# A change to a kernel

A Trainium2 kernel in raw Bass. Each change is traced through the code before it is run; then its result is given, and at the end why.

## The inputs

The reference program's inputs, by name, type and shape:

~~~text
x: float32 [8, 64, 256]
ctx_1024: float32 [8, 1601, 256]
fside_1xSxS2_0: float32 [1, 64, 1601]
L0_xattn_W1: float32 [256, 256]
L0_xattn_b1: float32 [256]
L0_xattn_W2: float32 [256, 256]
L0_xattn_b2: float32 [256]
L0_attn_Wq: float32 [256, 256]
L0_attn_Wk: float32 [256, 256]
L0_attn_Wv: float32 [256, 256]
L0_attn_Wb: float32 [16, 256]
L0_attn_Wo: float32 [256, 256]
L0_attn_conv_q: float32 [256, 4]
L0_attn_conv_k: float32 [256, 4]
L0_attn_conv_v: float32 [256, 4]
L0_attn_o_norm_w: float32 [16]
L0_ffn_gate_w: float32 [16, 256]
L0_ffn_expert_bias: float32 [16]
L0_ffn_w_gate: float32 [16, 256, 256]
L0_ffn_w_up: float32 [16, 256, 256]
L0_ffn_w_down: float32 [16, 256, 256]
L0_ffn_shared_gate_w: float32 [256, 256]
L0_ffn_shared_up_w: float32 [256, 256]
L0_ffn_shared_down_w: float32 [256, 256]
L1_xattn_w_sim: float32 [768]
L1_xattn_b_sim: float32 [1]
L1_xattn_W_qv: float32 [1024, 256]
L1_xattn_b_qv: float32 [256]
L1_attn_Wq: float32 [256, 256]
L1_attn_bq: float32 [256]
L1_attn_Wk: float32 [256, 256]
L1_attn_bk: float32 [256]
L1_attn_Wv: float32 [256, 256]
L1_attn_bv: float32 [256]
L1_attn_Wo: float32 [256, 256]
L1_attn_bo: float32 [256]
L1_ffn_Wr: float32 [8, 256]
L1_ffn_br: float32 [8]
L1_ffn_W1: float32 [8, 1024, 256]
L1_ffn_b1: float32 [8, 1024]
L1_ffn_W2: float32 [8, 256, 1024]
L1_ffn_b2: float32 [8, 256]
~~~

## The kernel

This version passes the check below. Parts that the changes do not touch are left out, as marked.

~~~python
from contextlib import ExitStack
import concourse.bass as bass
from concourse import mybir
F32 = mybir.dt.float32
F32R = mybir.dt.float32r
ALU = mybir.AluOpType
ACT = mybir.ActivationFunctionType
AX = mybir.AxisListType
P = 128
B, S, D = 8, 64, 256
T = B * S
NT = T // P
DC = D // P
KEYS = 1601
KT = -(-KEYS // P)
BANK = 512
KB4 = -(-KEYS // BANK)
H, HD = 16, 16
HC = H // DC
TAPS = 4
E0 = 16
E1, F1 = 8, 1024
FC = F1 // P
OVER = (T - 1) // P
NB = E1 + OVER
# ... lines 26 to 33 left out
C_B1, C_B2, C_CONV, C_ON, C_S1, C_S2, C_S3, C_BQ, C_BK, C_F1 = 0, 2, 4, 28, 30, 32, 34, 36, 38, 40
NCOLS = C_F1 + E1 * FC
XCOLS = C_F1 + NB * FC
# ... lines 37 to 47 left out
def perceiver(nc, x_in, ctx_n, ctx_t, mask_in, w_small, cols_in, rows_in, narrow_in, wqv_in,
              w_ffn0, w_ffn1, b2_in, out, stages):
    with ExitStack() as ctx:
        def sb(name, shape):
            return ctx.enter_context(nc.sbuf_tensor(name, shape, F32))
        def sem(name):
            return ctx.enter_context(nc.semaphore(name))
        X = sb("X", [P, NT, D])
        XN = sb("XN", [P, NT, D])
        XT = sb("XT", [P, DC, T])
# ... lines 58 to 67 left out
        further = ctx.enter_context(nc.sbuf_tensor("further", [1, OVER], mybir.dt.int32))
        stats = sb("stats", [P, NT, 6])
        mv = sb("mv", [P, NT, 2])
        std = sb("std", [P, NT])
# ... lines 72 to 78 stand in the diff
        scratch = nc.dram_tensor("scratch", [2, B, D, S], F32, kind="Internal").ap()
        scratch_beta = nc.dram_tensor("scratch_beta", [B, H, S], F32, kind="Internal").ap()
        def cut(at, *shape):
            n = 1
            for m in shape:
                n *= m
            v = big[:, at:at + n]
            if len(shape) == 2:
                v = v.rearrange("p (a b) -> p a b", a=shape[0])
# ... lines 88 to 98 stand in the diff
        maskP = cut(0, KEYS)
        prob = [cut(1601, KEYS), cut(3202, KEYS)]
        probT = [cut(4804, KT, P), cut(6468, KT, P)]
        QT = cut(8132, DC, T)
# ... lines 103 to 105 left out
        F3, F4 = cut(9156, DC, T), cut(10180, DC, T)
        HQT = cut(11204, DC, T)
# ... lines 108 to 132 left out
        betaT = big[0:H, 11784:11784 + T]
        qsq = cut(11784, DC, T)
        QM = cut(12808, DC * HC // 2, P)
        AT = [cut(3072, H, S), cut(4096, H, S), cut(1024, H, S),
              XN[:].rearrange("p i c -> p (i c)").rearrange("p (h t) -> p h t", h=H)]
# ... lines 138 to 140 left out
        OTr = cut(0, DC, T)
# ... lines 142 to 144 left out
        WG_L = [parts(f"WG_L{r}", 1024 * r, 2, DC, D) for r in range(2)]
        WD_L = [parts(f"WD_L{r}", 2048 + 512 * r, DC, D) for r in range(2)]
        WG_H = [parts(f"WG_H{r}", 3072 + 1024 * r, 2, DC, D) for r in range(2)]
        WD_H = [parts(f"WD_H{r}", 5120 + 512 * r, DC, D) for r in range(2)]
        G = cut(6144, DC, T)
# ... lines 150 to 153 left out
        HT_H = [parts(f"HT_H{r}", 7552 + 1024 * r, DC, T) for r in range(2)]
        HT_L = [parts(f"HT_L{r}", 9600 + 1024 * r, DC, T) for r in range(2)]
        XT_H, XT_L = parts("XT_H", 11648, DC, T), parts("XT_L", 12672, DC, T)
        KM = [cut(0, HC, T), cut(4096, HC, T)]
        QTT = cut(8192, DC, T)
# ... lines 159 to 163 left out
        bkm = cut(13856, HC)
        XD = cut(11264, DC, B, 2 * S)
# ... lines 166 to 175 stand in the diff
        posrow = cut(4736, T)
        diag = cut(5248, NT, P)
        rank, over = cut(5760, NT, E1), cut(5792, NT, E1)
        more, ostart, oend, shift = cut(5824, E1), cut(5832, E1), cut(5840, E1), cut(5848, E1)
        gt3 = cut(5856, E1, OVER)
        low_more = cut(5888, E1, E1)
# ... lines 182 to 190 stand in the diff
            for m in shape:
                n *= m
            v = ctx_nf[:, at:at + n]
            return v.rearrange("p (a b) -> p a b", a=shape[0]) if len(shape) == 2 else v
        before = room(2048, P)
# ... lines 196 to 202 stand in the diff
        order = room(2592, OVER, E1)
        jump = room(2616, E1)
# ... lines 205 to 210 stand in the diff
        ld_cn = [sem(f"ld_cn{r}") for r in range(2)]
        ld_wg = [sem(f"ld_wg{r}") for r in range(2)]
        ld_wd = [sem(f"ld_wd{r}") for r in range(2)]
        ld_we = [sem(f"ld_we{r}") for r in range(2)]
# ... lines 215 to 217 left out
        ln_stat, ln_std, ln_xn, ln_tr, ln_xt = (sem(n) for n in ("ln_stat", "ln_std", "ln_xn", "ln_tr", "ln_xt"))
# ... lines 219 to 241 left out
        gt_ready, gt_act, route_done = sem("gt_ready"), sem("gt_act"), sem("route_done")
# ... lines 243 to 245 left out
            sem(n) for n in ("x_high", "x_low", "wg_high", "wg_low", "wd_high", "wd_low", "h_high", "h_low"))
        f_ready, relu_a, relu_v, y1_ready, y1_taken = (
# ... lines 248 to 253 stand in the diff
        at_ready, at_a = sem("at_ready"), sem("at_a")
        ao_ready, aon_ready, aot_ready, aoc_ready, ay_ready, ay_taken = (
# ... lines 256 to 260 left out
        def turned_context(engine, fills):
            for f in fills:
                if (f % 2 == 0) != (engine is nc.scalar):
# ... lines 264 to 272 left out
                if engine is nc.scalar:
                    nc.scalar.activation(dst, src, ACT.Copy).then_inc(emptied_a, 1)
                else:
                    nc.vector.tensor_copy(dst, src).then_inc(emptied_v, 1)
        def column(at):
            return cols[:, at:at + 1] if isinstance(at, int) else cols[:, bass.ds(at, 1)]
        def bcast(v, shape):
            return v.rearrange("p (n o) -> p n o", o=1).to_broadcast(shape)
        def bcast_mid(v, shape):
            return v.rearrange("p (o n) -> p o n", o=1).to_broadcast(shape)
        @block.sync
        def _(sp):
# ... lines 285 to 321 left out
            if stages > 2:
                sp.wait_ge(xa_done, 2)
                def weights0(e, r, src):
                    if not isinstance(e, int) or e > 1:
# ... lines 326 to 344 left out
            if stages > 5:
                def weights(b, src):
                    r = b % 2
                    sp.dma_start(WE1[r], src[:, 0:2048].rearrange("p (c n) -> p c n", c=DC)).then_inc(ld_we[r], 16)
                    sp.dma_start(WE2[r], src[:, 2048:4096].rearrange("p (c n) -> p c n", c=FC)).then_inc(ld_we[r], 16)
# ... lines 350 to 352 left out
                with sp.Fori(1, E1 // 2) as g:
                    for r in range(2):
                        sp.wait_ge(y1_ready, 2 * g + (r - 1))
                        src = w_ffn1[bass.ds(2 * g + r, 1)].rearrange("e p n -> p (e n)")
                        sp.dma_start(WE1[r], src[:, 0:2048].rearrange("p (c n) -> p c n", c=DC)).then_inc(ld_we[r], 16)
                        sp.dma_start(WE2[r], src[:, 2048:4096].rearrange("p (c n) -> p c n", c=FC)).then_inc(ld_we[r], 16)
# ... lines 359 to 367 left out
        def _(pool):
            n = [0]
            def chain(ins):
                n[0] += 1
                ins.then_inc(pol, 1)
                pool.wait_ge(pol, n[0])
# ... lines 374 to 385 left out
            if stages > 1:
# ... lines 387 to 394 left out
                with pool.Fori(0, S // UNROLL) as g:
                    for r in range(UNROLL):
# ... lines 397 to 400 left out
                        pool.tensor_tensor(one[:, :, HD + 1], u, nega1[:, bass.ds(t + 1, 1)].to_broadcast([P, HD]),
                                           ALU.mult).then_inc(tok_p, 1)
                        pool.tensor_tensor(outer[r % 2], bcast(u, [P, HD, HD]),
                                           KN[:, bass.ds(t, 1)].to_broadcast([P, HD, HD]), ALU.mult).then_inc(tok_p, 1)
                        pool.tensor_tensor(two[:, :, HD + 2], u, nega2[:, bass.ds(t + 2, 1)].to_broadcast([P, HD]),
                                           ALU.mult).then_inc(tok_p, 1)
                        pool.tensor_copy(two[:, :, HD], VB[:, bass.ds(t + 2, 1)].rearrange(
                            "p o m -> p (o m)")).then_inc(tok_p, 1)
            if stages > 2:
                def low_gate(e, r):
                    pool.wait_ge(wg_high, e + 1)
                    pool.tensor_tensor(WG_L[r], WG[r], WG_H[r].bitcast(F32), ALU.subtract).then_inc(wg_low, 1)
                def low_down(e, r):
                    pool.wait_ge(wd_high, e + 1)
                    pool.tensor_tensor(WD_L[r], WD[r], WD_H[r].bitcast(F32), ALU.subtract).then_inc(wd_low, 1)
                low_gate(0, 0)
                low_gate(1, 1)
                with pool.Fori(0, E0 // 2 - 1) as g:
# ... lines 419 to 431 left out
            if stages > 5:
                def count(v, pattern, base=0, channel_multiplier=0):
                    pool.iota(v, pattern=pattern, base=base, channel_multiplier=channel_multiplier,
                              allow_small_or_imprecise_dtypes=True).then_inc(room_made, 1)
# ... lines 436 to 439 left out
                pool.affine_select(out=lower, in_=lower, compare_op=ALU.is_gt, fill=0.0, base=0,
                                   pattern=[[1, E1], [-1, E1]], channel_multiplier=0).then_inc(room_made, 1)
# ... lines 442 to 452 stand in the diff
            def chain(ins):
                n[0] += 1
                ins.then_inc(sca, 1)
                act.wait_ge(sca, n[0])
# ... lines 457 to 461 left out
            def deviation(k, func=None):
# ... lines 463 to 465 left out
                if func is not None:
# ... lines 467 to 470 left out
            def turned_norm(k):
                act.wait_ge(ln_tr, 2 * k + 1)
                act.activation(XT[:, 0], ps[:, 6], ACT.Copy).then_inc(ln_xt, 1)
            def cross(s):
# ... lines 475 to 482 left out
                for p in range(NT):
                    n = NT * s + p
                    for g in range(4):
                        act.wait_ge(pt_ready, 4 * n + g + 1)
                        w = min(4, KT - 4 * g)
                        for j in range(w):
                            k = keys_of(4 * g + j, P)
                            if j == 0 or k < P:
                                full = [i for i in range(w) if keys_of(4 * g + i, P) == P]
                                if j == 0 and full:
                                    last = act.activation(probT[p % 2][:, 4 * g:4 * g + len(full)],
                                                          ps[:, 4 + g % 2, 0:P * len(full)].rearrange(
                                                              "p (a b) -> p a b", b=P), ACT.Copy)
                                if k < P:
                                    last = act.activation(probT[p % 2][0:k, 4 * g + j],
                                                          ps[0:k, 4 + g % 2, P * j:P * (j + 1)], ACT.Copy)
# ... lines 499 to 501 left out
                    elif s:
                        act.wait_ge(small_v, 1)
                        act.activation(batt[0:NT], batt[0:NT], ACT.Exp).then_inc(small_a, 1)
                    if s:
                        act.wait_ge(on_ready, p + 1)
                        q = P * PAIR[n]
                        act.activation(HQT[:, :, q:q + P], ps[:, 7, 0:D].rearrange("p (c q) -> p c q", c=DC),
                                       ACT.Copy).then_inc(on_taken, 1)
            deviation(0, ACT.Exp)
            act.wait_ge(pj_ready, 1)
            act.activation(W21[:, 0], ps[:, 0, 0:D], ACT.Copy).then_inc(pj_a, 1)
            turned_norm(0)
            act.wait_ge(pj_ready, 2)
            act.activation(WFOLD[:, 0], ps[:, 2, 0:D], ACT.Copy).then_inc(pj_a, 1)
# ... lines 516 to 519 left out
            if stages > 1:
# ... lines 521 to 555 left out
                def keep(g):
                    for half in range(2):
                        n8 = UNROLL // 2 * half
                        act.wait_ge(tok, STEPS_V * (UNROLL * g + n8 + UNROLL // 2 - 1) + 4)
                        act.activation(U[:, UNROLL * g + n8:UNROLL * g + n8 + UNROLL // 2],
                                       uu[:, n8:n8 + UNROLL // 2], ACT.Copy).then_inc(u_kept, 1)
                def keys_queries(k):
# ... lines 563 to 572 left out
                    for m in range(DC):
                        h = HC * m + HC // 2 * part
                        act.activation(AT[i][:, h:h + HC // 2],
                                       ps[:, 7, 256 * m:256 * (m + 1)].rearrange("p (h t) -> p h t", t=S),
                                       ACT.Copy).then_inc(kq_taken, 1)
                def turned_u(rows_of, k):
                    act.activation(UT[rows_of].rearrange("p i (h m) -> p m i h", m=HD)[:, 8 * k:8 * (k + 1)],
                                   ps[rows_of, k].rearrange("p (m i h) -> p m i h", m=8, i=NT),
                                   ACT.Copy).then_inc(ut_taken, 1)
# ... lines 582 to 602 left out
                act.activation(OTr[:, 0], ps[:, 4], ACT.Copy, scale=cols[:, C_ON:C_ON + 1]).then_inc(ot_taken, 1)
            if stages > 2:
                norm(2, ACT.Sigmoid)
                act.wait_ge(ln_xt, 6)
                act.activation(XT_H, XT[:], ACT.Copy).then_inc(x_high, 1)
                def high_gate(r, loaded):
                    act.wait_ge(ld_wg[r], loaded)
                    act.activation(WG_H[r], WG[r], ACT.Copy).then_inc(wg_high, 1)
                def hidden(e, r, loaded):
# ... lines 612 to 616 left out
                    for m in range(DC):
                        act.wait_ge(h0_done, 2 * e + (m + 1))
                        act.activation(HT_H[r][:, m], G[:, m], ACT.Copy).then_inc(h_high, 1)
                    act.wait_ge(ld_wd[r], loaded)
                    act.activation(WD_H[r], WD[r], ACT.Copy).then_inc(wd_high, 1)
# ... lines 622 to 625 left out
                with act.Fori(0, E0 // 2 - 1) as g:
# ... lines 627 to 636 left out
            if stages > 4:
# ... lines 638 to 650 left out
                def turned_result(i):
# ... lines 652 to 654 left out
                    act.activation(OAT, ps[:, 5, 0:D].rearrange("p (a b) -> p a b", b=P), ACT.Copy).then_inc(aoc_ready, 1)
                weights_of(0)
                for i in range(NT):
                    for k in range(2):
                        act.wait_ge(at_ready, 2 * i + k + 1)
                        act.activation(PAT[i % 2][:, 4 * k:4 * k + 4], ps[:, 2 + k].rearrange("p (a b) -> p a b", b=P),
                                       ACT.Copy).then_inc(at_a, 1)
                    if i:
                        turned_result(i - 1)
                    if i + 1 < NT:
                        weights_of(i + 1)
# ... lines 666 to 673 stand in the diff
                            f = 4 * k + i
# ... lines 675 to 696 stand in the diff
            def chain(ins):
                n[0] += 1
                ins.then_inc(vec, 1)
                dve.wait_ge(vec, n[0])
# ... lines 701 to 706 left out
            def normalize(k):
# ... lines 708 to 716 left out
                for i in range(NT):
                    dve.tensor_scalar(XN[:, i], X[:, i], mv[:, i, 0:1], std[:, i:i + 1], ALU.subtract,
                                      ALU.mult).then_inc(ln_xn, 1)
# ... lines 720 to 723 left out
            def cross(s, row_weights=None):
                def scores(p):
# ... lines 726 to 729 left out
                    for j in range(KB4):
# ... lines 731 to 733 left out
                        at = slice(BANK * j, BANK * j + w)
                        dve.wait_ge(sc_ready, KB4 * k + j + 1)
                        if s == 0:
                            dve.scalar_tensor_tensor(prob[p % 2][:, at], ps[:, j, 0:w], crow[:, i:i + 1], maskP[:, at],
                                                     ALU.add, ALU.add).then_inc(sc_taken, 1)
                        else:
                            dve.tensor_scalar(prob[p % 2][:, at], ps[:, j, 0:w], crow[:, i:i + 1], None,
                                              ALU.add).then_inc(sc_taken, 1)
# ... lines 742 to 744 left out
                def finish(p):
# ... lines 746 to 750 left out
                    if s == 0:
                        dve.scalar_tensor_tensor(X[:, i], ps[:, 6, 0:D], rec[:, p:p + 1], X[:, i],
                                                 ALU.mult, ALU.add).then_inc(pv_taken, 1)
# ... lines 754 to 758 left out
                for p in range(NT):
                    if p + 1 < NT:
                        scores(p + 1)
                    elif s:
# ... lines 763 to 784 left out
            dve.tensor_scalar(QT[:, 1], ps[:, 1], SCALE, hscaled[:, 1:2], ALU.mult, ALU.add).then_inc(pj_v, 1)
# ... lines 786 to 790 left out
            if stages > 1:
# ... lines 792 to 834 left out
                def recur(first, end):
                    with dve.Fori(first, end) as g:
                        for r in range(UNROLL):
# ... lines 838 to 842 left out
                            dve.tensor_tensor(state[(r + 1) % 2], state[r % 2], outer[(r + 1) % 2],
                                              ALU.add).then_inc(tok, 1)
# ... lines 845 to 853 left out
                def scale_u(part):
                    t = slice(S // 2 * part, S // 2 * (part + 1))
                    dve.wait_ge(u_kept, S // UNROLL * (part + 1) + 1)
                    dve.tensor_tensor(U[:, t], U[:, t], bcast(nk[:, t], [P, S // 2, HD]), ALU.mult).then_inc(un_ready, 1)
# ... lines 858 to 900 left out
            if stages > 2:
                norm(2)
                dve.wait_ge(x_high, 1)
                dve.tensor_tensor(XT_L, XT[:], XT_H.bitcast(F32), ALU.subtract).then_inc(x_low, 1)
# ... lines 905 to 916 left out
                def split(e, r):
# ... lines 918 to 920 left out
                    for m in range(DC):
                        dve.wait_ge(h_high, 2 * e + (m + 1))
                        dve.tensor_tensor(HT_L[r][:, m], G[:, m], HT_H[r][:, m].bitcast(F32),
                                          ALU.subtract).then_inc(h_low, 1)
                def weigh(e, two_e):
                    for i in range(NT):
# ... lines 927 to 929 left out
                        dve.scalar_tensor_tensor(X[:, i], ps[:, 4 + i // 2, D * (i % 2):D * (i % 2 + 1)], w, X[:, i],
                                                 ALU.mult, ALU.add).then_inc(y0_taken, 1)
# ... lines 932 to 944 left out
            if stages > 3:
                norm(3)
                dve.wait_ge(ln_xt, 8)
                for c in range(DC):
                    dve.tensor_scalar(QT[:, c], XT[:, c], cols[:, C_S3 + c:C_S3 + c + 1],
                                      cols[:, C_S2 + c:C_S2 + c + 1], ALU.mult, ALU.add).then_inc(pj_v, 1)
# ... lines 951 to 955 left out
                def row_weights():
# ... lines 957 to 959 left out
                    dve.tensor_tensor(battv[0:NT], pm, bcast(bsum[0:NT], [NT, 2, S]), ALU.subtract).then_inc(small_v, 1)
# ... lines 961 to 973 left out
                for c in range(DC):
                    dve.tensor_tensor(F4[:, c].rearrange("p (b t) -> p b t", b=B),
                                      XT[:, c].rearrange("p (b t) -> p b t", b=B),
                                      bcast(hcb[:, c], [P, B, S]), ALU.mult).then_inc(bt_ready, 1)
                for i in range(NT):
                    dve.wait_ge(small_pe, 4 + i)
                    chain(dve.tensor_tensor(X[:, i], ps[:, 3 + i, 0:D], X[:, i], ALU.add))
                dve.sem_inc(xa_done, 1)
            if stages > 4:
# ... lines 983 to 985 left out
                for i in range(NT):
                    chain(dve.tensor_tensor(X[:, i], X[:, i], rows[:, R_BO:R_BO + D], ALU.add))
                chain(dve.memset(VM, 0.0))
                dve.wait_ge(qk_ready, DC + 2)
                for h in range(HC):
                    dve.tensor_scalar(KM[1][:, h], ps[:, 3], cols[:, C_BK + 1:C_BK + 2],
                                      headmask[:, h:h + 1], ALU.add, ALU.mult).then_inc(k_v, 1)
                for b in range(B):
                    dve.wait_ge(v_ready, b + 1)
                    for half in range(2):
# ... lines 996 to 998 left out
                        dve.tensor_tensor(VM[q, b, :, HD * half:HD * (half + 1)], src, bias, ALU.add).then_inc(v_taken, 1)
                def scaled(i):
# ... lines 1001 to 1003 left out
                    dve.tensor_tensor(PA[i % 2], sc, bcast(am, [P, H, S]), ALU.subtract).then_inc(sub_done, 1)
                def weighted(i):
# ... lines 1006 to 1012 left out
                    dve.tensor_tensor(ON.rearrange("p (h m) -> p h m", h=H),
                                      ps[:, 4, 0:D].rearrange("p (h m) -> p h m", h=H),
                                      bcast(asum, [P, H, HD]), ALU.mult).then_inc(aon_ready, 1)
                def add(i):
                    dve.wait_ge(ay_ready, i + 1)
                    dve.tensor_tensor(X[:, i], ps[:, 6, 0:D], X[:, i], ALU.add).then_inc(ay_taken, 1)
                scaled(0)
                for i in range(NT):
# ... lines 1021 to 1024 left out
                    if i:
                        add(i - 1)
                add(NT - 1)
                dve.wait_ge(ay_taken, NT)
                dve.sem_inc(xa_done, 1)
            if stages > 5:
                norm(5)
                dve.wait_ge(gt_ready, 2)
                chain(dve.tensor_tensor(lg, ps[:, 4, 0:NT * E1].rearrange("p (a b) -> p a b", a=NT),
                                        bcast_mid(rows[:, R_BR:R_BR + E1], [P, NT, E1]), ALU.add))
                chain(dve.reduce_max(lmax, lg, axis=AX.X))
                chain(dve.tensor_tensor(eq, lg, bcast(lmax, [P, NT, E1]), ALU.is_equal))
                chain(dve.tensor_tensor(eq, eq, index[:], ALU.mult))
# ... lines 1038 to 1043 stand in the diff
                total = ps[:, 4, 96:96 + E1]
                chain(dve.tensor_tensor(gt3, bcast(total, [P, E1, OVER]), full, ALU.is_gt))
                chain(dve.reduce_sum(more, gt3, axis=AX.X))
                chain(dve.tensor_tensor(low_more, bcast_mid(more, [P, E1, E1]), lower, ALU.mult))
                chain(dve.reduce_sum(ostart, low_more, axis=AX.X))
                for ins in (dve.scalar_tensor_tensor(shift, ostart, float(P), jump, ALU.mult, ALU.add),
                            dve.tensor_tensor(oend, ostart, more, ALU.add),
                            dve.tensor_scalar(over, ranks, float(P), None, ALU.is_ge)):
                    ins.then_inc(vec, 1)
                    n[0] += 1
                chain(dve.tensor_tensor(rank, ranks, bcast_mid(own_block, [P, NT, E1]), ALU.add))
                chain(dve.tensor_tensor(over, over, bcast_mid(shift, [P, NT, E1]), ALU.mult))
# ... lines 1056 to 1074 stand in the diff
                dve.tensor_copy(further[:], oexp[0:1]).then_inc(further_ready, 1)
# ... lines 1076 to 1097 stand in the diff
                for j in range(OVER):
                    chain(dve.tensor_tensor(obias, cols[:, C_F1:NCOLS].rearrange("p (e f) -> p f e", e=E1),
                                            bcast_mid(osel[:, j], [P, FC, E1]), ALU.mult))
                    at = NCOLS + FC * j
# ... lines 1102 to 1111 stand in the diff
                                            X[:, i:i + 2].rearrange("p a b -> p (a b)"), ALU.add))
                dve.sem_inc(xa_done, 1)
        @block.tensor
        def _(pe):
            pe.wait_ge(consts, 5)
            def norm(k, wait=True):
                for c in range(DC):
                    for i in range(NT):
                        if c == 0:
                            pe.wait_ge(ln_xn, NT * k + i + 1)
                        last = pe.transpose(ps[:, 6 + c, P * i:P * (i + 1)], XN[:, i, P * c:P * (c + 1)], ident[:])
# ... lines 1123 to 1236 left out
            for i in range(NT):
                terms_of = [(XT[:, c, P * i:P * (i + 1)], hcol[:, c:c + 1]) for c in range(DC)]
# ... lines 1239 to 1245 left out
            if stages > 1:
# ... lines 1247 to 1257 left out
                for i in range(NT):
                    for m in range(DC):
                        at = H * i + HC * m
# ... lines 1261 to 1276 left out
                def turn_u(part):
# ... lines 1278 to 1280 left out
                    for m in range(HD):
                        for half in range(2):
                            at = S * half + S // 2 * part
# ... lines 1284 to 1288 left out
                def outputs(part):
                    pe.wait_ge(ut_taken, 4 + 2 * part)
                    for i in range(NT):
                        pe.wait_ge(kq_masked, NT * part + i + 1)
                        for h in range(H):
                            for half in range(2):
                                at = S * half + S // 2 * part
# ... lines 1296 to 1298 left out
                                last = pe.matmul(ps[q, 2 + i // 2, col:col + HD], AT[i][keys, h, S // 2 * part:],
                                                 UT[keys, i, HD * h:HD * (h + 1)],
                                                 start=(part == 0 and i % 2 == 0 and h == 0), stop=(part == 1),
                                                 skip_group_check=True)
# ... lines 1303 to 1366 left out
            if stages > 3:
# ... lines 1368 to 1388 left out
                for c in range(DC):
                    for i in range(NT):
                        at = B * c + 2 * i
# ... lines 1392 to 1467 left out
            if stages > 5:
                norm(5)
                gates(N_ROUTE, E1, 4)
                pe.wait_ge(route_done, 1)
                pe.wait_ge(room_made, 10)
                for i in range(NT + 1):
                    for k in range(min(i + 1, NT)):
                        at = 64 + E1 * i
                        last = pe.matmul(ps[:, 4, at:at + E1], before if k == i else ones, oh[:, k],
                                         start=(k == 0), stop=(k == min(i, NT - 1)))
                last.then_inc(gt_ready, 1)
# ... lines 1479 to 1520 stand in the diff
                                     start=(i % 2 == 0), stop=False, skip_group_check=True)
                last.then_inc(put_done, 1)
                for i in range(NT):
# ... lines 1524 to 1535 stand in the diff
           L0_attn_Wv, L0_attn_Wb, L0_attn_Wo, L0_attn_conv_q, L0_attn_conv_k, L0_attn_conv_v, L0_attn_o_norm_w,
           L0_ffn_gate_w, L0_ffn_expert_bias, L0_ffn_w_gate, L0_ffn_w_up, L0_ffn_w_down, L0_ffn_shared_gate_w,
# ... lines 1538 to 1544 left out
    def chunked(w):
        w = a(w)
        *lead, r, n = w.shape
# ... lines 1548 to 1550 left out
    def columns(v):
        return a(v).reshape(-1, P).T
# ... lines 1553 to 1556 left out
    arrays = {
        "x": chunked(a(x).reshape(T, D)),
# ... lines 1559 to 1577 left out
        "w_ffn1": np.concatenate([
            chunked(turned(L1_ffn_W1)).reshape(E1, P, DC * F1), chunked(turned(L1_ffn_W2)).reshape(E1, P, FC * D)], axis=2),
# ... lines 1580 to 1583 left out
    args = [nc.dram_tensor(f"in_{k}", v.shape, F32, kind="ExternalInput").ap() for k, v in arrays.items()]
# ... lines 1585 to 1588 left out
~~~

## The check

Each version is built for the chip and then run in the instruction-level simulator with its race detector on. The run must end, and the outputs must be finite and agree with the reference within bounds. A version can fail by a data race, a semaphore race, a deadlock, NaN or inf, wrong values, a read of memory that it has not written, or a refusal by the build. The simulator fills memory that was never written with NaN and refuses most reads of bytes that still belong to an earlier tile.

## Change 1, to the kernel above

~~~diff
--- before.py
+++ after.py
@@ -72,7 +72,9 @@
         warm = sb("warm", [P, 1])
         big_at = -(-nc.sbuf_base // 32) * 32
         big = sb("big", [P, 14336])
+        ctx_t_at = -(-nc.sbuf_base // 32) * 32
         CTX_T = sb("CTX_T", [P, 2, 2, DC, KEYS])
+        ctx_n_at = -(-nc.sbuf_base // 32) * 32
         CTX_N = sb("CTX_N", [P, 2, 2, KT, D])
         ps = ctx.enter_context(nc.psum_tensor("ps", [P, 8, BANK], F32))
         psf = ps[:].rearrange("p b n -> p (b n)")
@@ -88,11 +90,13 @@
             elif len(shape) == 3:
                 v = v.rearrange("p (a b c) -> p a b c", a=shape[0], b=shape[1])
             return v
-        def parts(name, at, *shape):
+        def parts(name, at, *shape, room_at=big_at):
             n = 1
             for m in shape:
                 n *= m
-            t = nc.alloc_sbuf_tensor_at(name, [P, n], F32R, offset=big_at + 4 * at)
+            t = nc.alloc_sbuf_tensor_at(name, [P, n], F32R, offset=room_at + 4 * at)
+            if len(shape) == 1:
+                return t[:]
             if len(shape) == 2:
                 return t[:].rearrange("p (a b) -> p a b", a=shape[0])
             return t[:].rearrange("p (a b c) -> p a b c", a=shape[0], b=shape[1])
@@ -166,10 +170,14 @@
         VM = CTX_N[:].rearrange("p a b c k -> p (a b c k)")[:, 0:B * H * HD].rearrange(
             "p (b h m) -> p b h m", b=B, h=HC)
         HF = cut(0, FC, P)
-        XG = [cut(1024, DC, P), cut(1280, DC, P)]
+        XG = cut(1024, DC, 2 * P)
         YB = [cut(1536, D), cut(1792, D)]
-        PG = [cut(2048, NT, P), cut(2560, NT, P)]
-        PS = [cut(3072, T), cut(3584, T)]
+        HF_H, HF_L = parts("HF_H", 2048, FC, P), parts("HF_L", 3072, FC, P)
+        PG = parts("PG", 6272, NT, 2 * P)
+        XN_H, XN_L = parts("XN_H", 7296, NT, D), parts("XN_L", 8320, NT, D)
+        PS = [parts(f"PS{r}", 9344 + 512 * r, T) for r in range(2)]
+        YB_H = [parts(f"YB_H{r}", 10368 + 256 * r, D) for r in range(2)]
+        YB_L = [parts(f"YB_L{r}", 10880 + 256 * r, D) for r in range(2)]
         lg, oh, eq = cut(4096, NT, E1), cut(4128, NT, E1), cut(4160, NT, E1)
         lmax, lmin = cut(4192, NT), cut(4196, NT)
         ohT = big[0:E1, 4200:4200 + T]
@@ -182,9 +190,9 @@
         ended = cut(5952, OVER, E1)
         oexp = cut(5976, OVER)
         pos = cut(5984, NT)
-        posm = cut(6000, NB, NT)
-        osel = cut(6048, OVER, E1)
-        obias = cut(6080, FC, E1)
+        posm = cut(6144, NB + 1, NT)
+        osel = cut(6000, OVER, E1)
+        obias = cut(6024, FC, E1)
         ctx_nf = CTX_N[:].rearrange("p a b c k -> p (a b c k)")
         def room(at, *shape):
             n = 1
@@ -196,7 +204,7 @@
         ones = room(2176, P)
         slots = room(2304, P)
         slotcol = room(2432, NB)
-        first_slot = room(2448, NB, NT)
+        first_slot = room(2624, NB + 1, NT)
         lower = room(2496, E1, E1)
         own_block = room(2560, E1)
         full = room(2568, E1, OVER)
@@ -205,6 +213,8 @@
         ctx_tf = CTX_T[:].rearrange("p a b c k -> p (a b c k)")
         WE1 = [ctx_tf[:, at:at + 2048].rearrange("p (c n) -> p c n", c=DC) for at in (0, 8192)]
         WE2 = [ctx_tf[:, at:at + 2048].rearrange("p (c n) -> p c n", c=FC) for at in (2048, 10240)]
+        WE2_H = [parts(f"WE2_H{r}", 4096 + 2048 * r, FC, D, room_at=ctx_n_at) for r in range(2)]
+        WE2_L = [parts(f"WE2_L{r}", at, FC, D, room_at=ctx_t_at) for r, at in ((0, 2048), (1, 10240))]
         WQV = ctx_tf[:, 4096:6144].rearrange("p (c n) -> p c n", c=2 * NT)
         ld_x, ld_w, ld_mask, ld_rest = sem("ld_x"), sem("ld_w"), sem("ld_mask"), sem("ld_rest")
         ld_ct = [sem(f"ld_ct{r}") for r in range(2)]
@@ -248,6 +258,8 @@
             sem(n) for n in ("f_ready", "relu_a", "relu_v", "y1_ready", "y1_taken"))
         room_made, pg_ready, xg_ready, xg_taken, ps_ready, put_done, further_ready = (
             sem(n) for n in ("room_made", "pg_ready", "xg_ready", "xg_taken", "ps_ready", "put_done", "further_ready"))
+        xn_high, xn_low, we_high, we_low, hf_high_a, hf_low, y1_high, y1_low = (
+            sem(n) for n in ("xn_high", "xn_low", "we_high", "we_low", "hf_high_a", "hf_low", "y1_high", "y1_low"))
         qk_ready, q_taken, k_a, k_v = sem("qk_ready"), sem("q_taken"), sem("k_a"), sem("k_v")
         xd_ready, v_ready, v_taken = sem("xd_ready"), sem("v_ready"), sem("v_taken")
         as_ready, sub_done, pa_ready = sem("as_ready"), sem("sub_done"), sem("pa_ready")
@@ -442,11 +454,18 @@
                 pool.memset(ones, 1.0).then_inc(room_made, 1)
                 count(slots, [[1, P]])
                 count(slotcol, [[P, NB]], channel_multiplier=1)
-                count(first_slot, [[P, NB], [0, NT]])
+                count(first_slot, [[P, NB + 1], [0, NT]])
                 count(own_block, [[P, E1]])
                 count(full, [[0, E1], [P, OVER]], base=P)
                 count(order, [[1, OVER], [0, E1]])
                 count(jump, [[-P, E1]], base=P * (E1 - 1))
+                def low_part(b, r):
+                    pool.wait_ge(we_high, b + 1)
+                    pool.tensor_tensor(WE2_L[r], WE2[r], WE2_H[r].bitcast(F32), ALU.subtract).then_inc(we_low, 1)
+                low_part(0, 0)
+                with pool.Fori(0, NB // 2) as g:
+                    for r in range(2):
+                        low_part(2 * g + (r + 1), 1 - r)
         @block.scalar
         def _(act):
             n = [0]
@@ -666,8 +685,13 @@
                 turned_result(NT - 1)
             if stages > 5:
                 norm(5)
-                act.wait_ge(route_done, 2)
-                def body(b, r):
+                def high_part(r, loaded):
+                    act.wait_ge(ld_we[r], loaded)
+                    act.activation(WE2_H[r], WE2[r], ACT.Copy).then_inc(we_high, 1)
+                def gathered(pair):
+                    act.wait_ge(xg_ready, pair + 1)
+                    act.activation(XG, ps[:, 2].rearrange("p (c q) -> p c q", c=DC), ACT.Copy).then_inc(xg_taken, 1)
+                def body(b, r, pair, loaded):
                     for k in range(2):
                         act.wait_ge(f_ready, 4 * b + (2 * k + 1))
                         for i in range(2):
@@ -675,22 +699,26 @@
                             last = act.activation(HF[:, f], ps[:, 4 * k, P * i:P * (i + 1)], ACT.Relu,
                                                   bias=column(FC * b + (C_F1 + f)))
                         last.then_inc(relu_a, 1)
-                    if not (isinstance(b, int) and b == NB - 1):
-                        act.wait_ge(xg_ready, b + 2)
-                        act.activation(XG[1 - r], ps[:, 2, 0:DC * P].rearrange("p (c q) -> p c q", c=DC),
-                                       ACT.Copy).then_inc(xg_taken, 1)
+                        act.wait_ge(relu_a, 2 * b + (k + 1))
+                        act.activation(HF_H[:, 4 * k:4 * k + 2], HF[:, 4 * k:4 * k + 2], ACT.Copy).then_inc(hf_high_a, 1)
+                    if r == 1:
+                        gathered(pair + 1)
+                    if loaded is not None:
+                        high_part(1 - r, loaded)
                     act.wait_ge(y1_ready, b + 1)
-                    act.activation(YB[r], ps[:, 3, 0:D], ACT.Copy).then_inc(y1_taken, 1)
-                act.wait_ge(xg_ready, 1)
-                act.activation(XG[0], ps[:, 2, 0:DC * P].rearrange("p (c q) -> p c q", c=DC),
-                               ACT.Copy).then_inc(xg_taken, 1)
-                body(0, 0)
+                    act.activation(YB[r], ps[:, 3, 0:D], ACT.Copy)
+                    act.activation(YB_H[r], ps[:, 3, 0:D], ACT.Copy).then_inc(y1_high, 1)
+                act.wait_ge(ln_xn, 6 * NT)
+                act.activation(XN_H, XN[:], ACT.Copy).then_inc(xn_high, 1)
+                high_part(0, 32)
+                gathered(0)
+                body(0, 0, 0, 32)
                 act.wait_ge(ps_ready, 3)
                 with act.Fori(0, E1 // 2) as g:
-                    for r in range(2):
-                        body(2 * g + (r + 1), 1 - r)
-                for b in range(E1 + 1, NB):
-                    body(b, b % 2)
+                    body(2 * g + 1, 1, g, 32 * g + 64)
+                    body(2 * g + 2, 0, g + 1, 32 * g + 64)
+                body(E1 + 1, 1, E1 // 2, 32 * (NB // 2 + 1))
+                body(E1 + 2, 0, E1 // 2 + 1, None)
         @block.vector
         def _(dve):
             n = [0]
@@ -1038,6 +1066,8 @@
                 chain(dve.tensor_reduce(lmin, eq, op=ALU.min, axis=AX.X))
                 chain(dve.tensor_tensor(oh, index[:], bcast(lmin, [P, NT, E1]), ALU.is_equal))
                 dve.sem_inc(route_done, 1)
+                dve.wait_ge(xn_high, 1)
+                dve.tensor_tensor(XN_L, XN[:], XN_H.bitcast(F32), ALU.subtract).then_inc(xn_low, 1)
                 dve.wait_ge(room_made, 10)
                 dve.wait_ge(gt_ready, 3)
                 ranks = ps[:, 4, 64:64 + NT * E1].rearrange("p (a b) -> p a b", a=NT)
@@ -1056,19 +1086,20 @@
                 chain(dve.tensor_tensor(rank, rank, over, ALU.add))
                 chain(dve.tensor_tensor(rank, rank, oh, ALU.mult))
                 chain(dve.reduce_sum(pos, rank, axis=AX.X))
-                chain(dve.tensor_tensor(posm, bcast_mid(pos, [P, NB, NT]), first_slot, ALU.subtract))
-                def gather_map(b, r):
-                    at = posm[:, b] if isinstance(b, int) else posm[:, bass.ds(b, 1)].rearrange("p o n -> p (o n)")
-                    dve.tensor_tensor(PG[r], bcast_mid(slots, [P, NT, P]), bcast(at, [P, NT, P]),
-                                      ALU.is_equal).then_inc(pg_ready, 1)
-                gather_map(0, 0)
+                chain(dve.tensor_tensor(posm, bcast_mid(pos, [P, NB + 1, NT]), first_slot, ALU.subtract))
+                def gather_map(pair):
+                    for half in range(2):
+                        at = (posm[:, 2 * pair + half] if isinstance(pair, int)
+                              else posm[:, bass.ds(2 * pair + half, 1)].rearrange("p o n -> p (o n)"))
+                        dve.tensor_tensor(PG[:, :, P * half:P * (half + 1)], bcast_mid(slots, [P, NT, P]),
+                                          bcast(at, [P, NT, P]), ALU.is_equal).then_inc(pg_ready, 1)
+                gather_map(0)
                 for i in range(NT):
                     chain(dve.tensor_scalar(diag[:, i], ident[:], pos[:, i:i + 1], None, ALU.mult))
                 dve.sem_inc(route_done, 1)
                 dve.wait_ge(gt_ready, 4)
                 chain(dve.tensor_copy(ohT, ps[0:E1, 5]))
                 dve.sem_inc(route_done, 1)
-                gather_map(1, 1)
                 chain(dve.tensor_tensor(ended, bcast_mid(oend, [P, OVER, E1]), order, ALU.is_le))
                 chain(dve.reduce_sum(oexp, ended, axis=AX.X))
                 chain(dve.tensor_scalar(oexp, oexp, float(E1 - 1), None, ALU.min))
@@ -1076,22 +1107,33 @@
                 dve.wait_ge(gt_ready, 5)
                 dve.tensor_copy(posrow, ps[:, 5]).then_inc(ps_ready, 1)
                 dve.wait_ge(ps_ready, 1)
-                def body(b, r):
+                def low_of(k, b, f):
+                    dve.tensor_tensor(HF_L[:, f:f + 2], HF[:, f:f + 2], HF_H[:, f:f + 2].bitcast(F32),
+                                      ALU.subtract).then_inc(hf_low, 1)
+                def body(b, r, pair):
                     for k in range(2):
+                        f0 = 4 * k + 2
                         dve.wait_ge(f_ready, 4 * b + (2 * k + 2))
                         for i in range(2):
-                            f = 4 * k + 2 + i
-                            last = dve.tensor_scalar(HF[:, f], ps[:, 4 * k + 1, P * i:P * (i + 1)],
-                                                     column(FC * b + (C_F1 + f)), 0.0, ALU.add, ALU.max)
+                            last = dve.tensor_scalar(HF[:, f0 + i], ps[:, 4 * k + 1, P * i:P * (i + 1)],
+                                                     column(FC * b + (C_F1 + f0 + i)), 0.0, ALU.add, ALU.max)
                         last.then_inc(relu_v, 1)
+                        dve.wait_ge(hf_high_a, 2 * b + (k + 1))
+                        low_of(k, b, f0 - 2)
+                        dve.wait_ge(relu_v, 4 * b + (2 * k + 1))
+                        dve.tensor_copy(HF_H[:, f0:f0 + 2], HF[:, f0:f0 + 2]).then_inc(relu_v, 1)
+                        dve.wait_ge(relu_v, 4 * b + (2 * k + 2))
+                        low_of(k, b, f0)
                     at = slotcol[:, b:b + 1] if isinstance(b, int) else slotcol[:, bass.ds(b, 1)]
                     if not isinstance(b, int) or b > 1:
                         dve.wait_ge(put_done, b)
                     dve.tensor_scalar(PS[r], posrow, at, None, ALU.is_equal).then_inc(ps_ready, 1)
-                    if not isinstance(b, int) or b + 2 < NB:
-                        dve.wait_ge(xg_ready, b + 1)
-                        gather_map(b + 2, r)
-                body(0, 0)
+                    if r == 0 and not (isinstance(b, int) and b == NB - 1):
+                        dve.wait_ge(xg_ready, pair + 1)
+                        gather_map(pair + 1)
+                    dve.wait_ge(y1_high, b + 1)
+                    dve.tensor_tensor(YB_L[r], YB[r], YB_H[r].bitcast(F32), ALU.subtract).then_inc(y1_low, 1)
+                body(0, 0, 0)
                 chain(dve.tensor_scalar(oexp, oexp, float(-E1), None, ALU.add))
                 chain(dve.tensor_tensor(osel, bcast(oexp, [P, OVER, E1]), bcast_mid(index[:, 0], [P, OVER, E1]),
                                         ALU.is_equal))
@@ -1102,10 +1144,10 @@
                     chain(dve.reduce_sum(cols[:, at:at + FC], obias, axis=AX.X))
                 dve.sem_inc(ps_ready, 1)
                 with dve.Fori(0, E1 // 2) as g:
-                    for r in range(2):
-                        body(2 * g + (r + 1), 1 - r)
-                for b in range(E1 + 1, NB):
-                    body(b, b % 2)
+                    body(2 * g + 1, 1, g)
+                    body(2 * g + 2, 0, g + 1)
+                body(E1 + 1, 1, E1 // 2)
+                body(E1 + 2, 0, E1 // 2 + 1)
                 dve.wait_ge(put_done, NB + 1)
                 for i in range(0, NT, 2):
                     chain(dve.tensor_tensor(X[:, i:i + 2].rearrange("p a b -> p (a b)"), ps[:, 6 + i // 2],
@@ -1479,42 +1521,47 @@
                 for i in range(NT):
                     last = pe.transpose(ps[0:E1, 5, P * i:P * (i + 1)], oh[:, i], ident[:])
                 last.then_inc(gt_ready, 1)
-                def gather(b, r):
-                    pe.wait_ge(pg_ready, b + 1)
+                def gather(pair):
+                    pe.wait_ge(pg_ready, 2 * pair + 2)
                     for c in range(DC):
-                        for i in range(NT):
-                            last = pe.matmul(ps[:, 2, P * c:P * (c + 1)], XN[:, i, P * c:P * (c + 1)], PG[r][:, i],
-                                             start=(i == 0), stop=(i == NT - 1))
+                        terms_of = [(x, i) for i in range(NT) for x in (XN_H, XN_L)]
+                        for k, (x, i) in enumerate(terms_of):
+                            last = pe.matmul(ps[:, 2, 2 * P * c:2 * P * (c + 1)], x[:, i, P * c:P * (c + 1)], PG[:, i],
+                                             start=(k == 0), stop=(k == 2 * NT - 1))
                     last.then_inc(xg_ready, 1)
                 def put(b, r, final):
-                    pe.wait_ge(y1_taken, b + 1)
+                    pe.wait_ge(y1_low, b + 1)
                     pe.wait_ge(ps_ready, b + 2 if isinstance(b, int) and b == 0 else b + 3)
                     for i in range(NT):
-                        last = pe.matmul(ps[:, 6 + i // 2, D * (i % 2):D * (i % 2 + 1)], PS[r][:, P * i:P * (i + 1)],
-                                         YB[r], start=False, stop=final, skip_group_check=True)
+                        for y in (YB_H, YB_L):
+                            last = pe.matmul(ps[:, 6 + i // 2, D * (i % 2):D * (i % 2 + 1)],
+                                             PS[r][:, P * i:P * (i + 1)], y[r],
+                                             start=False, stop=(final and y is YB_L), skip_group_check=True)
                     last.then_inc(put_done, 1)
-                def body(b, r, load):
-                    pe.wait_ge(xg_taken, b + 1)
+                def body(b, r, pair, load):
+                    pe.wait_ge(xg_taken, pair + 1)
                     pe.wait_ge(ld_we[r], load)
                     for k, bank in enumerate((0, 1, 4, 5)):
                         for i in range(2):
                             f = 2 * k + i
                             for c in range(DC):
                                 last = pe.matmul(ps[:, bank, P * i:P * (i + 1)], WE1[r][:, c, P * f:P * (f + 1)],
-                                                 XG[r][:, c], start=(c == 0), stop=(c == DC - 1))
+                                                 XG[:, c, P * r:P * (r + 1)], start=(c == 0), stop=(c == DC - 1))
                         last.then_inc(f_ready, 1)
-                    if not isinstance(b, int) or b + 1 < NB:
-                        gather(b + 1, 1 - r)
+                    if r == 1:
+                        gather(pair + 1)
                     if not isinstance(b, int) or b:
                         put(b - 1, 1 - r, False)
+                    pe.wait_ge(we_low, b + 1)
                     for f in range(FC):
-                        if f % 4 == 0:
-                            pe.wait_ge(relu_a, 2 * b + (f // 4 + 1))
-                        elif f % 4 == 2:
-                            pe.wait_ge(relu_v, 2 * b + (f // 4 + 1))
-                        last = pe.matmul(ps[:, 3, 0:D], HF[:, f], WE2[r][:, f], start=(f == 0), stop=(f == FC - 1))
+                        if f % 2 == 0:
+                            pe.wait_ge(hf_low, 4 * b + (f // 2 + 1))
+                        for k, (h, w) in enumerate(((HF_H, WE2_H), (HF_H, WE2_L), (HF_L, WE2_H))):
+                            last = pe.matmul(ps[:, 3, 0:D], h[:, f], w[r][:, f], start=(f == 0 and k == 0),
+                                             stop=(f == FC - 1 and k == 2))
                     last.then_inc(y1_ready, 1)
-                gather(0, 0)
+                pe.wait_ge(xn_low, 1)
+                gather(0)
                 pe.wait_ge(route_done, 3)
                 for i in range(NT):
                     last = pe.matmul(ps[:, 6 + i // 2, D * (i % 2):D * (i % 2 + 1)], ohT[:, P * i:P * (i + 1)], b2e[:],
@@ -1524,12 +1571,12 @@
                     last = pe.matmul(ps[:, 5, P * i:P * (i + 1)], ones, diag[:, i], start=True, stop=True)
                 last.then_inc(gt_ready, 1)
                 pe.wait_ge(ps_ready, 1)
-                body(0, 0, 32)
+                body(0, 0, 0, 32)
                 with pe.Fori(0, E1 // 2) as g:
-                    for r in range(2):
-                        body(2 * g + (r + 1), 1 - r, 32 * g + 32 * (r + 1))
-                for b in range(E1 + 1, NB):
-                    body(b, b % 2, 32 * (b // 2 + 1))
+                    body(2 * g + 1, 1, g, 32 * g + 32)
+                    body(2 * g + 2, 0, g + 1, 32 * g + 64)
+                body(E1 + 1, 1, E1 // 2, 32 * (E1 // 2 + 1))
+                body(E1 + 2, 0, E1 // 2 + 1, 32 * (E1 // 2 + 2))
                 put(NB - 1, (NB - 1) % 2, True)
 STAGES = 6
 def kernel(x, ctx_1024, fside_1xSxS2_0, L0_xattn_W1, L0_xattn_b1, L0_xattn_W2, L0_xattn_b2, L0_attn_Wq, L0_attn_Wk,
~~~

### Trace

1. Hunks in order.
 - `ctx_t_at` and `ctx_n_at` are taken before CTX_T and CTX_N. `parts` gains `room_at` and a 1-D form.
 - XG becomes one 512-column buffer. New F32R buffers are HF_H/L, PG (pair-wide), XN_H/L, PS, YB_H/L.
 - posm, osel, obias and first_slot move; WE2_H goes in CTX_N and WE2_L in CTX_T.
 - Eight semaphores are added.
 - Pool: first_slot is longer, and `low_part` is new.
 - ACT: `high_part`, `gathered`, HF_H, YB_H, XN_H; `route_done` 2 wait removed.
 - DVE: XN_L, pair maps, HF_L, HF_H for its half, YB_L.
 - PE: `gather(pair)` in bank 2, split `put`, three-term second product in bank 3.

2. Layout of big. OVER=511//128=3, NB=11. HF 0-1024, XG 1024-1536, YB 1536-2048, HF_H 2048-3072, HF_L 3072-4096. Routing buffers start at 4096; pos ends 5988, osel 6000-6024, obias 6024-6088, posm 6144-6192 (12×4). PG 6272-7296, XN_H to 8320, XN_L to 9344, PS to 10368, YB_H to 10880, YB_L to 11392. Nothing printed overlaps, and 14336 is not passed.

3. Layout of the context areas. `room` ends with jump at 2624 and first_slot 2624-2672. WE2_H is 4096-8192 of CTX_N, whose row is 2·2·13·256=13312. WE2_L sits at 2048 and 10240 of CTX_T, exactly on WE2. Is that a clobber? `low_part` computes `WE2[r] - WE2_H[r]` elementwise in place after `we_high`, so ACT has already read the original, and PE now reads only WE2_H and WE2_L. The alias is harmless provided the reload is ordered.

4. Weight reload. SP waits `y1_ready, 2 * g + (r - 1)` for block 2g+r, that is, block 2g+r-2 finished. PE reached that increment after `we_low`, so the Pool write and PE reads are over. The loads of blocks 8-10 are left out. ACT's counts: block 1 has 32; at g=0, block 2 waits ld_we[0]≥64 and block 3 ld_we[1]≥64; at g=3, blocks 8 and 9 wait 160; body 9 waits 32·(5+1)=192 for block 10. Slot 0 loads for 0,2,4,6,8,10 total 192, slot 1 for 1,3,5,7,9 total 160. PE asks 160 for block 9 and 192 for block 10. They agree.

5. WE2_H reuse. ACT in body b writes the other slot for b+1, last read by Pool and PE for b-1. ACT waited `y1_ready` b at the end of body b-1. Closed. Pool visits 0, then 2g+1 slot 1 and 2g+2 slot 0 through 10, eleven visits for eleven `we_high`.

6. Start of the stage. ACT waits `ln_xn, 6 * NT`=24, which is four increments for each of norms 0-5, before XN_H. With the `route_done` wait gone, could XN_H hit live attention buffers? DVE's norm 5 follows `add(NT-1)`, which waited `ay_ready` 4 at the end of PE's attention chain, so reaching 24 orders that PE work. XG and HF are held back by `xg_ready` and `f_ready`. DVE waits `xn_high` before XN_L, PE waits `xn_low` before gather(0). XN is not rewritten in this stage's printed lines.

7. Pair gathering. gather_map(0) raises pg_ready to 2; PE gather(0) waits 2 and raises xg_ready to 1. DVE body 0 waits xg_ready 1 then makes map 1 (pg_ready 4). PE body 1 gathers pair 1 waiting 4, after its reads of XG. ACT body 1 waits xg_ready 2 and then overwrites XG, so PE's earlier reads are finished. At g=3, DVE body 8 has pair 4, waits xg_ready 5 and writes map 5; is xg_ready 5 present? PE body 7 ran gather(4), the fifth. PE body 9 waits pg_ready 12 and runs gather(5); ACT body 9 waits 6. The map reads posm indices 10 and 11, within 12. Index 11 covers slots after 1408 and is unused. DVE body 10 makes no further map.

8. Bank 2: outputs are columns 0-256 and 256-512, 2 KiB. The second group's start clears written-bits but not the first group's data, as the Trainium skill's PSUM page states, and the first group is complete. PE waited `xg_taken, pair + 1` before overwriting. Odd body 1 waits 1, body 2 waits 2, body 10 waits 6; six takes are made.

9. Hidden halves. relu_a rises twice a block, so ACT waits 2b+k+1 before HF_H. DVE's relu_v now rises four times a block: the relu gives 4b+2k+1, the copy 4b+2k+2, both matching its waits. Does anyone still use the old relu_v count? The PE waits are replaced by hf_low. hf_low order is f=0,2,4,6, giving 4b+1 to 4b+4; PE wants 4b+f//2+1. For b=10 the last is 44, equal to 11·4.

10. Same-engine reads of fresh writes: ACT's copy after relu waits relu_a; DVE's copy and subtract wait relu_v. DVE's subtract of ACT's half waits hf_high_a 2b+k+1. Next block's HF, HF_H and HF_L writes: ACT has passed y1_ready b+1, DVE y1_high b+1, both after PE consumed every half. Banks 0,1,4,5 are also drained before PE moves to b+1, since y1 needed all four hf_low.

11. Results. ACT reads bank 3 twice, in FIFO order, with y1_high on the second. DVE waits it and writes YB_L, PE's put waits y1_low. Bank 3 is rewritten by block b+1 only after put(b) in PE order, thus after both ACT reads. YB_H slot reuse: ACT body b waits y1_ready b+1, following put(b-1), beyond put(b-2). DVE YB_L reuse: it waited `put_done, b`, where the bias step is 1 and put(j) gives j+2, so put(b-2) is complete.

12. ps_ready: posrow 1, PS0 2, `sem_inc` 3, block b gives b+3, final 13. Put(0) runs in the loop and waits 3; put(8) waits 11; put(10) waits 13. DVE's final wait is put_done 12, supplied by put(10).

13. Is there a cycle? PE body b needs at put(b-1) y1_low b; that needs DVE's end of body b-1, then ACT's YB, which needs y1_ready b, already issued. ACT's earlier high_part waits on SP, which waits block b-2. In body 9 ACT waits gather(5), issued by PE ahead of put(8) and needing only map 5 from DVE body 8 before its y1_high wait. No arrow returns.

14. Operands. Each changed matmul pair is F32R with F32R, or F32 with F32 for WE1 and XG. Pool touches SBUF only. PG, PS, YB and HF parts are written through F32R views, and the high parts of YB and HF are subtracted through `.bitcast(F32)`, as XT_H is. One-hot maps are exact in a reduced format; high plus low recovers XN and YB; the second product omits only low×low, a tiny term.

15. Forecast: no fault is found. The riskiest access is the in-place WE2_L write beside the reload; `pe.wait_ge(we_low, b + 1)` ahead of y1_ready closes it for the printed loads. Unseen remain the loads of blocks 8-10 and any unlisted tenants of the reused areas. A pass is expected.

Verdict before the run: it passes the check (chance of passing: 85 in 100).

### Result

The version passed the check.

## Why change 1 passed

A near version deadlocked:

~~~text
DeadlockException: Deadlock detected!
simulate(): machine quiescent with 7 timeline(s) still parked — deadlock:
  Core 0: ACT waits for DVE, DVE waits for ACT.
  The program has branches, so an instruction said to be still to come may never run.
  Core 0: ACT is stuck at I-1445 (EventSemaphore, just before kernel.py:713): route_done (Sem185) is 1 and must be >= 2. DVE I-3327 (EventSemaphore, just before kernel.py:1102) would add 1, but comes 21 instructions after I-3291, where DVE is stuck; 1 more instruction would add to it.
[cut]
~~~

From that version to this one:

~~~diff
--- before.py
+++ after.py
@@ -686,5 +686,4 @@
             if stages > 5:
                 norm(5)
-                act.wait_ge(route_done, 2)
                 def high_part(r, loaded):
                     act.wait_ge(ld_we[r], loaded)
~~~

The change could most easily have broken at the start of the last stage, where ACT now feeds DVE. ACT makes `XN_H` with `.then_inc(xn_high, 1)`. DVE raises `route_done` to 1, executes `dve.wait_ge(xn_high, 1)`, and only much later, after the `diag` loop, raises `route_done` to 2. If ACT still had `act.wait_ge(route_done, 2)` after `norm(5)`, it would stand before the only increment of `xn_high`, so each engine would need the other to move first.

The near version shows this. ACT is parked with `route_done` at 1, needing 2; DVE would add 1, but 21 instructions after I-3291, where it is stuck. The message says each waits for the other. The part of it shown does not name DVE's semaphore; `xn_high` is likely, since that wait lies between the two increments. The only difference between the versions is the deletion of ACT's wait.

Nothing printed still needs it. ACT takes XN at `act.wait_ge(ln_xn, 6 * NT)`, 24. Its first ReLU waits `f_ready`, which follows `xg_taken`, `xg_ready`, then `pg_ready` and `xn_low`, hence DVE's routing up to `gather_map(0)`.

The deciding rule comes from the code and the message: a wait must not precede, on its own engine, an increment that the awaited engine needs first.

On a chip. No chip run of this version is shown, and a pass in the simulator leaves that open.

The trace in hindsight. The outcome was right, but the central risk was only half traced. Step 6 named the removed `route_done` wait and asked only about live buffers; `ln_xn` at 24 answers that for XN. It also noted that DVE waits `xn_high` before XN_L, but did not ask whether ACT could reach that increment. Step 13 looked for a cycle only among the block bodies, so its "No arrow returns" does not cover the startup exchange. Steps 4, 7, 9, 11 and 12 recount correctly: 160 and 192 for the loads, 12 for `pg_ready`, 44 for `hf_low`, 13 for `ps_ready`, 12 for `put_done`. Step 4 rested on the unprinted loads of blocks 8 to 10, and step 15 on unseen tenants of reused areas; the result settles both for the simulator only.

To carry over. When a change makes an engine produce an operand that another engine awaits between two increments of one semaphore, check that the producer does not wait for the later increment before producing; include the startup code as well as the loop.
